# A change to a kernel

A Trainium2 kernel in raw Bass. Each change is traced through the code before it is run; then its result is given, and at the end why.

## The inputs

From the reference program:

~~~python
kernel_name = 'mk_vit_tower_d2_tok_img1024_r4_8b0eca'
~~~

The reference program's inputs, by name, type and shape:

~~~text
x: float32 [2, 5, 128, 128]
L0_tok_W: float32 [320, 256]
L0_tok_gamma: float32 [256]
L0_attn_w_in: float32 [768, 256]
L0_attn_b_in: float32 [768]
L0_attn_w_out: float32 [256, 256]
L0_attn_b_out: float32 [256]
L0_ffn_router_w: float32 [64, 256]
L0_ffn_w_gate: float32 [64, 256, 192]
L0_ffn_w_up: float32 [64, 256, 192]
L0_ffn_w_down: float32 [64, 192, 256]
L0_ffn_ws_gate_up: float32 [256, 384]
L0_ffn_ws_down: float32 [192, 256]
L1_attn_Wqk: float32 [256, 128]
L1_attn_bqk: float32 [128]
L1_attn_Wv: float32 [256, 256]
L1_attn_bv: float32 [256]
L1_attn_gamma: float32 [2, 128]
L1_attn_beta: float32 [2, 128]
L1_attn_rel_emb: float32 [32, 1]
L1_ffn_router_w: float32 [8, 256]
L1_ffn_w1: float32 [8, 1024, 256]
L1_ffn_b1: float32 [8, 1024]
L1_ffn_w2: float32 [8, 256, 1024]
L1_ffn_b2: float32 [8, 256]
~~~

## The kernel

This version passes the check below. Parts that the changes do not touch are left out, as marked.

~~~python
from contextlib import ExitStack
import numpy as np
import concourse.bass as bass
from concourse import mybir
F32 = mybir.dt.float32
BF16 = mybir.dt.bfloat16
I32 = mybir.dt.int32
U32 = mybir.dt.uint32
ALU = mybir.AluOpType
ACT = mybir.ActivationFunctionType
AX_X = mybir.AxisListType.X
P = 128
D = 256
KD = D // P
T = 512
NT = T // P
# ... lines 17 to 23 left out
SCORE_BANKS = 6
ATT_SCALE = 1.0 / HD ** 0.5
E0, K0, F0, CAP = 64, 8, 192, 128
FH = F0 // 2
GU = KD * 2 * F0
DN = 2 * D
RING = 4
BA, BB = 16, 8
# ... lines 32 to 38 stand in the diff
TILES1 = (K1 * T + E1 * (P - 1)) // P
CB = 16
FAR = 1023.0
NOWHERE = 8192.0
NEG = -1e30
C_IDENT, C_EXP0, C_EXP1, C_ROW128 = (i * P for i in range(4))
C_DIAG = 4 * P
C_LOW0 = C_DIAG + 64
# ... lines 47 to 50 left out
C_TILE1 = C_ROW1 + K1
# ... lines 52 to 56 left out
def constants():
# ... lines 58 to 67 left out
    c[:, C_LOW_ROW:C_LOW_ROW + 1] = 1 + K0 * p % P
    c[:, C_HIGH_ROW:C_HIGH_ROW + NT] = K0 * (p + P * np.arange(NT)[None, :]) // P * P
    c[:, C_ROW1:C_ROW1 + K1] = 1 + K1 * p + np.arange(K1)[None, :]
    c[:, C_TILE1:C_TILE1 + NT] = K1 * P * np.arange(NT)
# ... lines 72 to 90 left out
def vit_tower(nc, x_in, tok_w, gamma, consts, counters, buckets, w_in, bq_in, bk_in, bv_in, w_out, b_out,
              router0, gate_up, down, shared_gu, shared_dn, wqk, bqk, wv, bv1, gam1, bet1, rel,
              router1, w1, w2, b1, b2, out):
    rows0 = nc.dram_tensor("rows0", (T, D), F32).ap()
    rows1 = nc.dram_tensor("rows1", (T, D), F32).ap()
    y0 = nc.dram_tensor("y0", (T * K0, D), F32).ap()
    y1 = nc.dram_tensor("y1", (T * K1, D), F32).ap()
    bias_rows = nc.dram_tensor("bias_rows", (P, 2 * P), F32).ap()
    with ExitStack() as ctx:
# ... lines 100 to 103 left out
        ps = [ctx.enter_context(nc.psum_tensor(f"bank{i}", [P, 512], F32)) for i in range(8)]
        w1_sb = sb("w1_sb", [P, E1 * KD * F1])
        w2_sb = sb("w2_sb", [P, E1 * KF * D])
        ring_gu_all = sb("ring_gu_all", [P, RING * GU])
        ring_gu = [ring_gu_all[:, u * GU:(u + 1) * GU] for u in range(RING)]
# ... lines 109 to 116 left out
        wqk_sb = sb("wqk_sb", [P, KD * ZQK])
        wv_sb = sb("wv_sb", [P, KD * D])
        bv1_bc = sb("bv1_bc", [P, D])
        r1_sb = sb("r1_sb", [P, KD * E1])
        z_cols = sb("z_cols", [P, 5])
        b1_sb = sb("b1_sb", [P, E1 * KF])
        bias1 = sb("bias1", [P, P])
        h = sb("h", [P, NT, D])
        a = sb("a", [P, NT, D])
        aT = sb("aT", [P, KD, T])
# ... lines 127 to 132 left out
        def at(start, *dims, parts=P):
            n = int(np.prod(dims))
            v = pool[0:parts, start:start + n]
            if len(dims) == 1:
                return v
            names = "abcd"[:len(dims)]
            return v.rearrange(f"p ({' '.join(names)}) -> p {' '.join(names)}",
                               **{k: d for k, d in zip(names[1:], dims[1:])})
        ident = con[:, C_IDENT:C_IDENT + P]
# ... lines 142 to 152 left out
        q_one = w2_sb[:, E1 * KF * D // 2:].rearrange("p (h t) -> p h t", h=HEADS)
# ... lines 154 to 167 left out
        hot8 = at(5888, K0, E0)
        top8 = sb("top8", [P, NT, 8])
        r_small = sb("r_small", [P, 4 * NT])
        wt8 = sb("wt8", [P, NT, K0])
# ... lines 172 to 178 left out
        mid = at(2560, 512)
        row_f, row_g = at(6656, E0), at(6720, E0)
        sel = at(4608, E0, BB)
        tok0 = sb("tok0", [P, E0], I32)
        row0 = sb("row0", [P, E0], I32)
        sil = at(7168, 2, F0)
        hid = at(7552, 2, F0)
        hidT = hidT_bvec[0:FH, :].rearrange("p (a b) -> p a b", a=2)
# ... lines 187 to 193 stand in the diff
        qz = at(2560, NT, P)
        kz = at(3072, NT, P)
        v1 = at(3584, NT, D)
        sc = at(5632, NT, P)
        pT = at(5120, NT, P)
        m1 = sb("m1", [P, NT])
        s1 = sb("s1", [P, NT])
        i1 = sb("i1", [P, NT])
        lg1 = at(4608, NT, E1)
        mask1 = at(4640, NT * E1 // 2).bitcast(BF16).rearrange("p (i e) -> p i e", i=NT)
        pos1 = at(4672, NT, E1)
        addr1 = at(4704, NT, E1)
        tmp1 = at(4736, NT, E1)
        cnt = at(4768, 4, E1)
        start1 = at(4800, 3, E1)
        hot = at(4832, NT, K1, E1)
        ad = at(4896, NT, K1)
        ww = at(4904, NT, 4)
        oneA1 = at(0, NT * K1 * P // 2).bitcast(BF16).rearrange("p (i k s) -> p i k s", i=NT, k=K1)
        rhsB1 = at(1024, NT * K1 * CB).bitcast(BF16).rearrange("p (n i k s) -> p n i k s", n=2, i=NT, k=K1)
        oneB1 = at(1152, NT, K1, CB)
        mid1 = at(1280, 16, CB)
        sel1 = at(4928, 16, CB)
        tend = at(5472, 16, E1)
        ecol = at(5600, 16)
        idx8 = sb("idx8", [P, NT, 8], U32)
        adr_i = sb("adr_i", [P, NT * K1], I32)
        dga = sb("dga", [P, NT * K1], I32)
# ... lines 222 to 225 left out
        b2_bc = at(6144, E1 * D)
# ... lines 227 to 231 left out
        yb1 = at(3328, 2, D)
        acc_in1 = at(0, NT, K1, D)
        buck_sb = at(3840, 2 * P, parts=BUCKETS + 1)
        rel_sb = sb("rel_sb", [BUCKETS + 1, 1])
        names = """tok_in tokb_in con_in bvec_in attn_in late_in b2_in ffn_in rows0_out zero_set zero_out rows1_out
            bias_mm bias_sb bias_out bias_in fin_out
            tok_mm var_ready std_ready rows_ready T_mm T_sb q_mm k_mm v_mm qcol_ready q0_ready q1_ready k_ready v_ready
            score_mm max_done exp_done hb_ready proj_mm
# ... lines 240 to 246 stand in the diff
            dve_chain""".split()
        s = {n: sem(n) for n in names}
        (tok_in, tokb_in, con_in, bvec_in, attn_in, late_in, b2_in, ffn_in, rows0_out, zero_set, zero_out, rows1_out,
         bias_mm, bias_sb, bias_out, bias_in, fin_out,
         tok_mm, var_ready, std_ready, rows_ready, T_mm, T_sb, q_mm, k_mm, v_mm, qcol_ready, q0_ready, q1_ready, k_ready, v_ready,
         score_mm, max_done, exp_done, hb_ready, proj_mm,
# ... lines 253 to 259 stand in the diff
         dve_chain) = s.values()
        ring_in = [sem(f"ring_in{u}") for u in range(RING)]
        xg_in = [sem(f"xg_in{u}") for u in range(4)]
        y_out = [sem(f"y_out{u}") for u in range(4)]
        take_in = [sem(f"take_in{u}") for u in range(NT)]
        g_in = [sem(f"g_in{u}") for u in range(2)]
        g_out = [sem(f"g_out{u}") for u in range(2)]
        take1_in = [sem(f"take1_in{u}") for u in range(NT)]
        def tile(i):
            return slice(i * P, (i + 1) * P)
        def spread(ap, axis, n):
            v = ap.unsqueeze(axis)
            shape = list(v.shape)
            shape[axis] = n
            return v.broadcast_to(shape)
        def ptr(tensor, start, size=1):
            return tensor[:, bass.ds(start, size)]
# ... lines 277 to 285 stand in the diff
            sp.dma_start(xa, x_in[0:P, :]).then_inc(tok_in, 16)
            sp.dma_start(wa, tok_w[0:P, :]).then_inc(tok_in, 16)
            sp.dma_start(xb, x_in[P:FEAT, :].rearrange("(k p) t -> p k t", p=FB)).then_inc(tokb_in, 16)
            sp.dma_start(wb, tok_w[P:FEAT, :].rearrange("(k p) d -> p k d", p=FB)).then_inc(tokb_in, 16)
            sp.dma_start(win, w_in).then_inc(attn_in, 16)
            sp.dma_start(bvec_bc[:, 0:D], bv_in.partition_broadcast(P)).then_inc(bvec_in, 16)
            sp.dma_start(bvec_bc[:, D:2 * D], b_out.partition_broadcast(P)).then_inc(bvec_in, 16)
            sp.dma_start(wout_sb[:, :], w_out).then_inc(attn_in, 16)
            sp.dma_start(r0_sb[:, :], router0).then_inc(attn_in, 16)
            def load_expert(e, u):
                sp.dma_start(ring_gu[u], gate_up[bass.ds(e, 1), :, :].squeeze(0)).then_inc(ring_in[u], 16)
                sp.dma_start(ring_dn[u][:, :], down[bass.ds(e, 1), :, :].squeeze(0)).then_inc(ring_in[u], 16)
            sp.dma_start(ring_gu[RING - 1], shared_gu).then_inc(ring_in[RING - 1], 16)
            sp.dma_start(ring_dn[RING - 1][:, :], shared_dn).then_inc(ring_in[RING - 1], 16)
            for e in range(RING - 1):
                load_expert(e, e)
            def load_w2(e):
                sp.dma_start(w2_sb[:, e * KF * D:(e + 1) * KF * D], w2[e]).then_inc(ffn_in, 16)
            for e in range(E1):
                sp.dma_start(w1_sb[:, e * KD * F1:(e + 1) * KD * F1], w1[e]).then_inc(ffn_in, 16)
            for e in range(E1 // 2):
                load_w2(e)
            sp.wait_ge(zero_set, 1)
            sp.dma_start(y0.rearrange("(c p) d -> p c d", p=P), spread(zeros, 1, T * K0 // P)).then_inc(zero_out, 16)
            sp.wait_ge(exp_done, HEADS * NT)
            for e in range(E1 // 2, E1):
                load_w2(e)
            sp.wait_ge(s_dn, NT)
            load_expert(RING - 1, RING - 1)
            with sp.Fori(0, E0 // RING - 1) as it:
                for u in range(RING):
                    e = sp.snap(it * RING + u)
                    sp.wait_ge(y_mm, e + 3)
                    load_expert(e + RING, u)
# ... lines 320 to 328 stand in the diff
                sp.dma_start(acc_in1[:, i, :, :], y1[i * P * K1:(i + 1) * P * K1, :].rearrange("(p k) d -> p k d", k=K1)).then_inc(take1_in[i], 16)
            for i in range(NT):
                sp.wait_ge(final_ready, K1 * (i + 1))
                sp.dma_start(out[tile(i), :], h[:, i, :]).then_inc(fin_out, 16)
            sp.wait_ge(fin_out, 16 * NT)
        @block.gpsimd
        def _(pool_e):
            for dst, src in ((wqk_sb[:, :], wqk), (wv_sb[:, :], wv),
                             (bv1_bc[:, :], bv1.partition_broadcast(P)), (r1_sb[:, :], router1),
                             (z_cols[:, 0:1], bqk), (z_cols[:, 1:3], gam1), (z_cols[:, 3:5], bet1),
                             (b1_sb[:, :], b1)):
                pool_e.dma_start(dst, src).then_inc(late_in, 16)
            pool_e.wait_ge(rows_ready, NT)
            pool_e.wait_ge(bvec_in, 16 * 2)
            nc.gpsimd.tensor_tensor(h[:, :, :], h[:, :, :], spread(bvec_bc[:, D:2 * D], 1, NT),
                                    ALU.add).then_inc(hb_ready, 1)
# ... lines 345 to 354 left out
            def scatter(e, u, value):
# ... lines 356 to 359 left out
                pool_e.indirect_dma_start(y0, bass.IndirectOffsetOnAxis(out_ring[:, u:u + 1], 0), yb[:, u, :], None,
                                          bounds_check=T * K0 - 1, oob_is_err=False).then_inc(y_out[u], 16)
# ... lines 362 to 389 left out
            for j in range(TILES1):
# ... lines 391 to 394 left out
                pool_e.indirect_dma_start(y1, bass.IndirectOffsetOnAxis(row1[:, j:j + 1], 0), yb1[:, j % 2, :], None,
                                          bounds_check=T * K1 - 1, oob_is_err=False).then_inc(g_out[j % 2], 16)
        @block.scalar
        def _(act):
            act.dma_start(con[:, :], consts).then_inc(con_in, 16)
            act.dma_start(gamma_bc[:, :], gamma.partition_broadcast(P)).then_inc(con_in, 16)
            for dst, src in ((counts_f, counters), (buck_sb[:, :], buckets), (rel_sb[0:BUCKETS, :], rel)):
                act.dma_start(dst, src).then_inc(con_in, 16)
            act.dma_start(bqk0[:, 0:2], bq_in).then_inc(attn_in, 16)
            act.dma_start(bqk0[:, 2:4], bk_in).then_inc(attn_in, 16)
            def roots(count, tiles):
                act.wait_ge(var_ready, count)
                nc.scalar.activation(std[:, tiles], mv[:, tiles, 1], ACT.Sqrt).then_inc(std_ready, 1)
            all_tiles = slice(0, NT)
            roots(1, all_tiles)
            roots(2, all_tiles)
            act.wait_ge(attn_in, 16 * 5)
            def key_block(c):
                act.wait_ge(k_mm, c + 1)
                nc.scalar.activation(kT[:, c, :], ps[2 + c][:, :], ACT.Identity, bias=bqk0[:, 2 + c:3 + c]).then_inc(k_ready, 1)
# ... lines 415 to 417 left out
            for hd in range(8):
                if hd == 2:
                    key_block(1)
                nc.scalar.activation(q_one[:, 8 + hd, :], ps[1][:, :], ACT.Identity,
                                     scale=con[:, C_HEAD + hd:C_HEAD + hd + 1],
                                     bias=bq_one[:, 1, hd:hd + 1]).then_inc(q1_ready, 1)
            for u in range(NT * PAIRS):
                i, c, hd, bank = head_pair(u)
                act.wait_ge(max_done, u + 1)
                for par in range(2):
                    n = i * HEADS + 8 * c + hd + par
                    scores = ps[bank][:, par * SEQ:(par + 1) * SEQ]
                    nc.scalar.activation(scores, scores, ACT.Exp, scale=ATT_SCALE, bias=nmx[:, n:n + 1],
                                         accum_out=esum[:, n:n + 1]).then_inc(exp_done, 1)
# ... lines 432 to 434 left out
            act.dma_start(bias1[:, :], bass.AP(bias_rows.tensor, P - 1, [[2 * P - 1, P], [1, P]])).then_inc(bias_in, 16)
            roots(3, all_tiles)
# ... lines 437 to 441 left out
            for i in range(NT):
                nc.scalar.activation(pr[:, i, :], lg[:, i, :], ACT.Exp, bias=r_small[:, i:i + 1],
                                     accum_out=r_small[:, NT + i:NT + i + 1]).then_inc(soft_done, 1)
# ... lines 445 to 451 left out
            def shared_silu(i):
# ... lines 453 to 455 left out
                nc.scalar.activation(sil[:, i % 2, :], ps[i % 2][:, 0:F0], ACT.Silu).then_inc(s_silu, 1)
# ... lines 457 to 474 left out
            def silu(e, par):
                act.wait_ge(gu_mm, e + 3)
                act.wait_ge(hid_done, e + 1)
                nc.scalar.activation(sil[:, par, :], ps[par][:, 0:F0], ACT.Silu).then_inc(silu_done, 1)
            def turned(e, par):
                act.wait_ge(hT_mm, e + 3)
                act.wait_ge(y_mm, e + 1)
                nc.scalar.activation(hidT[:, par, :], ps[2 + par][0:FH, 0:D], ACT.Copy).then_inc(hT_sb, 1)
            silu(0, 0)
            with act.Fori(0, E0 // 4 - 1) as it:
                for u in range(4):
                    e = act.snap(it * 4 + u + 1)
                    turned(e - 1, u % 2)
                    silu(e, (u + 1) % 2)
            for e in range(E0 - 3, E0):
# ... lines 490 to 518 stand in the diff
            def gelu(j, par):
                act.wait_ge(g_b1, j + 1)
                act.wait_ge(g_y, j + 1)
                for n in range(2):
                    act.wait_ge(g_hT, 2 * j + n + 3)
                    for q in range(KF // 2):
                        f = n * (KF // 2) + q
                        ins = nc.scalar.activation(hT1[:, f, :], ps[2 + n][:, tile(q)], ACT.Gelu,
                                                   bias=b1j[:, par, f:f + 1])
# ... lines 528 to 535 left out
        def _(pe):
            def turn(count, i, bank, src):
                pe.wait_ge(rows_ready, count)
                for k in range(KD):
                    ins = nc.tensor.transpose(ps[bank][:, tile(k)], src[:, i, tile(k)], ident)
                ins.then_inc(T_mm, 1)
# ... lines 542 to 549 left out
            for i in range(NT):
                turn(i + 1, i, 4 + i, a)
            pe.wait_ge(T_sb, NT)
            pe.wait_ge(attn_in, 16 * 5)
            for c in range(KD):
                for which, done in ((0, q_mm), (1, k_mm)):
                    for k in range(KD):
                        lo = which * D + c * P
                        ins = nc.tensor.matmul(ps[2 * which + c][:, :], win[:, k, lo:lo + P], aT[:, k, :],
# ... lines 559 to 564 left out
            def values(i):
# ... lines 566 to 569 left out
                for k in range(KD):
                    ins = nc.tensor.matmul(ps[i % 2][:, 0:D], aT[:, k, tile(i)], win[:, k, 2 * D:3 * D],
                                           start=(k == 0), stop=(k == KD - 1))
                ins.then_inc(v_mm, 1)
            def project(i):
                pe.wait_ge(T_sb, NT + i + 1)
# ... lines 576 to 579 left out
            for u in range(NT * PAIRS):
                i, c, hd, bank = head_pair(u)
# ... lines 582 to 589 left out
                for par in range(2):
                    ins = nc.tensor.matmul(ps[bank][:, par * SEQ:(par + 1) * SEQ], q_one[:, 8 * c + hd + par, tile(i)],
# ... lines 592 to 595 left out
                if u >= PAIRS and u % PAIRS == 5:
                    turn(NT + i, i - 1, 0, opt)
                if u >= PAIRS and u % PAIRS == 7:
                    project(i - 1)
            turn(2 * NT, NT - 1, 0, opt)
            project(NT - 1)
            def logits(i):
                pe.wait_ge(T_sb, 2 * NT + i + 1)
                for k in range(KD):
                    ins = nc.tensor.matmul(ps[4 + i][:, 0:E0], aT[:, k, tile(i)],
                                           r0_sb[:, k * E0:(k + 1) * E0], start=(k == 0), stop=(k == KD - 1))
                ins.then_inc(log0_mm, 1)
            for i in range(NT):
                turn(2 * NT + i + 1, i, i, a)
# ... lines 610 to 612 left out
            def shared(i):
# ... lines 614 to 617 left out
                for k in range(KD):
                    ins = nc.tensor.matmul(ps[i % 2][:, 0:2 * F0], aT[:, k, tile(i)],
                                           ring_gu[u][:, k * 2 * F0:(k + 1) * 2 * F0], start=(k == 0), stop=(k == KD - 1))
                ins.then_inc(s_gu, 1)
            def shared_down(i):
                par, u = i % 2, RING - 1
                pe.wait_ge(s_hid, i + 1)
                for k in range(2):
                    ins = nc.tensor.transpose(ps[2][0:FH, tile(k)],
                                              hid[:, par, k * FH:(k + 1) * FH], ident)
# ... lines 628 to 635 left out
            def positions(bank, m, width, done, wanted):
                pe.wait_ge(wanted, 1)
                for i in range(NT):
                    for b in range(i + 1):
                        ins = nc.tensor.matmul(ps[bank][:, i * width:(i + 1) * width], upper if b == i else ones,
# ... lines 641 to 677 left out
            def turn_x(e, u, turn_no):
                pe.wait_ge(xg_in[u], 16 * turn_no)
                pe.wait_ge(xT_sb, e + 1)
                for k in range(KD):
                    ins = nc.tensor.transpose(ps[6 + u % 2][:, tile(k)], xg[:, u, tile(k)], ident)
# ... lines 683 to 691 left out
            def turn_h(e, u):
                pe.wait_ge(hid_done, e + 3)
                pe.wait_ge(hT_sb, e + 1)
                for k in range(2):
                    ins = nc.tensor.transpose(ps[2 + u % 2][0:FH, tile(k)], hid[:, u % 2, k * FH:(k + 1) * FH], ident)
# ... lines 697 to 712 left out
                    turn_h(e - 1, v)
                    gate_up_mm(e, (v + 1) % 4, it + (v + 1) // 4 + 1)
                    down_mm(e - 1, v)
            for e in range(E0 - 3, E0):
                if e + 1 < E0:
                    turn_x(e + 1, (e + 1) % 4, (e + 1) // 4 + 1)
                turn_h(e - 1, (e - 1) % 4)
                gate_up_mm(e, e % 4, e // 4 + 1)
# ... lines 721 to 757 stand in the diff
            positions(5, mask1, E1, pos1_mm, mask1_ready)
            pe.wait_ge(hot1_ready, 1)
            for n in range(NT * K1):
                i, k = divmod(n, K1)
                for part in range(2):
                    ins = nc.tensor.matmul(ps[6][:, 0:CB], oneA1[:, i, k, :], rhsB1[:, part, i, k, :],
                                           start=(n + part == 0), stop=(n == NT * K1 - 1 and part == 1))
            ins.then_inc(disp1_mm, 1)
# ... lines 766 to 769 left out
            pe.wait_ge(ffn_in, 16 * 2 * E1)
            for done, credit in ((g_xT, 2), (g_h1, 4), (g_hT, 2), (g_y, 1)):
                pe.sem_inc(done, credit)
            def turn_x1(j, par, turn_no):
                pe.wait_ge(g_in[par], 16 * turn_no)
                pe.wait_ge(g_xTs, j + 1)
                for k in range(KD):
                    ins = nc.tensor.transpose(ps[6 + par][:, tile(k)], xg1[:, par, tile(k)], ident)
                ins.then_inc(g_xT, 1)
            def expert_of(j):
                return pe.value_load(tile_e[0:1, bass.ds(j, 1)], min_val=0, max_val=E1 - 1)
# ... lines 781 to 798 left out
            def turn_h1(j):
                for n in range(2):
                    pe.wait_ge(g_h1s, 2 * j + n + 3)
                    pe.wait_ge(g_gelu, 2 * j + n + 1)
                    for q in range(KF // 2):
                        f = n * (KF // 2) + q
                        ins = nc.tensor.transpose(ps[2 + n][:, tile(q)], h1s[:, tile(f)], ident)
# ... lines 806 to 825 left out
        def _(dve):
            count = [0]
            def link(ins):
                count[0] += 1
                ins.then_inc(dve_chain, 1)
                dve.wait_ge(dve_chain, count[0])
# ... lines 832 to 834 left out
            def stats_of(i, src):
                return V.bn_stats(stats[:, i, :], src)
            def variances(tiles):
                for i in range(tiles.start, tiles.stop):
                    ins = V.bn_aggr(mv[:, i, :], stats[:, i, :])
                link(ins)
                V.tensor_scalar(mv[:, tiles, 1], mv[:, tiles, 1], EPS, None, ALU.add).then_inc(var_ready, 1)
            def reciprocals(count, tiles):
                dve.wait_ge(std_ready, count)
                link(V.reciprocal(rstd[:, tiles], std[:, tiles]))
            def normed(i):
                V.tensor_scalar(a[:, i, :], h[:, i, :], mv[:, i, 0:1], rstd[:, i:i + 1],
                                ALU.subtract, ALU.mult).then_inc(rows_ready, 1)
            def turned(count, i, bank, dst):
                dve.wait_ge(T_mm, count)
                V.tensor_copy(dst[:, :, tile(i)], ps[bank][:, 0:KD * P].rearrange("p (k t) -> p k t", k=KD)).then_inc(T_sb, 1)
            all_tiles = slice(0, NT)
            for i in range(NT):
                dve.wait_ge(tok_mm, i + 1)
                ins = stats_of(i, ps[i][:, 0:D])
            link(ins)
            variances(all_tiles)
            dve.wait_ge(con_in, 16 * 5)
            for i in range(NT):
                V.scalar_tensor_tensor(h[:, i, :], ps[i][:, 0:D], mv[:, i, 0:1], gamma_bc[:, :], ALU.subtract, ALU.mult)
            reciprocals(1, all_tiles)
            for i in range(NT):
                link(V.tensor_scalar(h[:, i, :], h[:, i, :], rstd[:, i:i + 1], None, ALU.mult))
                ins = stats_of(i, h[:, i, :])
            link(ins)
            variances(all_tiles)
# ... lines 866 to 877 left out
            def one_head(hd):
                V.tensor_scalar(q_one[:, hd, :], ps[0][:, :], con[:, C_HEAD + hd:C_HEAD + hd + 1],
                                bq_one[:, 0, hd:hd + 1], ALU.mult, ALU.add).then_inc(q0_ready, 1)
# ... lines 881 to 883 left out
            V.tensor_scalar(small[:, 0:2 * P], ps[7][:, 0:2 * P], float(ZQK) ** 0.5, None, ALU.mult).then_inc(bias_sb, 1)
            dve.wait_ge(bvec_in, 16 * 2)
            def values(i):
                dve.wait_ge(v_mm, i + 1)
                V.tensor_tensor(v0[:, i, :], ps[i % 2][:, 0:D], bvec_bc[:, 0:D], ALU.add).then_inc(v_ready, 1)
            def attended(i):
# ... lines 890 to 893 left out
                V.tensor_tensor(opt[:, i, :].rearrange("p (h d) -> p h d", h=HEADS),
                                v0[:, i, :].rearrange("p (h d) -> p h d", h=HEADS),
                                spread(erec[:, cols], 2, HD), ALU.mult).then_inc(rows_ready, 1)
# ... lines 897 to 902 left out
            for u in range(NT * PAIRS):
                i, c, hd, bank = head_pair(u)
# ... lines 905 to 907 left out
                V.tensor_scalar(nmx[:, n:n + 2], mx[:, n:n + 2], -ATT_SCALE, None, ALU.mult).then_inc(max_done, 1)
# ... lines 909 to 936 left out
            V.tensor_scalar(r_small[:, 0:NT], top8[:, :, 0], -1.0, None, ALU.mult).then_inc(nmax_ready, 1)
# ... lines 938 to 941 left out
            link(V.scalar_tensor_tensor(kept, pos, float(CAP), mask, ALU.is_lt, ALU.mult))
            link(V.scalar_tensor_tensor(t1, pos, FAR, kept, ALU.subtract, ALU.mult))
            link(V.tensor_scalar(slot_i[:, :].rearrange("p (i e) -> p i e", i=NT), t1, FAR, None, ALU.add))
# ... lines 945 to 951 left out
            def digits(i):
# ... lines 953 to 960 left out
                V.scalar_tensor_tensor(rhsB[:, i % 2, 0, :, :].rearrange("p g (e b) -> p (g e) b", b=BB),
                                       spread(rank[:, i, :], 2, BB), con[:, C_LOW_ROW:C_LOW_ROW + 1],
                                       oneB[:, i % 2, :, :], ALU.add, ALU.mult).then_inc(low_ready, 1)
            def shared_hidden(i):
# ... lines 965 to 967 left out
                V.tensor_tensor(hid[:, i % 2, :], ps[i % 2][:, F0:2 * F0], sil[:, i % 2, :], ALU.mult).then_inc(s_hid, 1)
            def shared_sum(i):
                dve.wait_ge(s_dn, i + 1)
                V.tensor_tensor(h[:, i, :], ps[4 + i % 2][:, 0:D], h[:, i, :], ALU.add).then_inc(s_res, 1)
# ... lines 972 to 975 left out
            V.tensor_tensor(mid.rearrange("p (g c) -> p g c", g=8), ps[7][:, :].rearrange("p (g c) -> p g c", g=8),
                            spread(con[:, C_DIAG:C_DIAG + 64], 1, 8), ALU.mult).then_inc(mid_ready, 1)
            dve.wait_ge(soft_done, NT)
            V.tensor_tensor(wt, pr, mask, ALU.mult)
            dve.wait_ge(slot_mm, 1)
            link(V.tensor_tensor(sel, ps[6][:, :].rearrange("p (e b) -> p e b", b=BB),
                                 spread(con[:, C_LOW0:C_LOW0 + BB], 1, E0), ALU.mult))
            link(V.tensor_reduce(row_f, sel, AX_X, ALU.add))
# ... lines 984 to 986 left out
            def empty_nowhere(row, f, g):
                link(V.tensor_scalar(g, f, 0.0, NOWHERE + 1, ALU.is_equal, ALU.mult))
                return V.scalar_tensor_tensor(row, f, -1.0, g, ALU.add, ALU.add)
# ... lines 990 to 1003 left out
            def hidden(e, par):
                dve.wait_ge(silu_done, e + 1)
                dve.wait_ge(hT_mm, e + 1)
                V.tensor_tensor(hid[:, par, :], ps[par][:, F0:2 * F0], sil[:, par, :], ALU.mult).then_inc(hid_done, 1)
# ... lines 1008 to 1012 left out
            def weights(i):
                one = slice(i, i + 1)
                link(V.tensor_tensor(hot8, spread(con[:, C_IOTA16:C_IOTA16 + K0], 2, E0), spread(rank[:, i, :], 1, K0), ALU.is_equal))
                link(V.tensor_tensor(hot8, hot8, spread(wt[:, i, :], 1, K0), ALU.mult))
                V.reciprocal(r_small[:, 2 * NT + i:2 * NT + i + 1], r_small[:, NT + i:NT + i + 1])
                link(V.tensor_reduce(wt8[:, i, :], hot8, AX_X, ALU.add))
                link(V.tensor_scalar(wt8[:, i, :], wt8[:, i, :], r_small[:, 2 * NT + i:2 * NT + i + 1], None, ALU.mult))
                link(V.tensor_reduce(r_small[:, 3 * NT + i:3 * NT + i + 1], wt8[:, i, :], AX_X, ALU.add))
                link(V.reciprocal(r_small[:, 2 * NT + i:2 * NT + i + 1], r_small[:, 3 * NT + i:3 * NT + i + 1]))
                link(V.tensor_scalar(wt8[:, i, :], wt8[:, i, :], r_small[:, 2 * NT + i:2 * NT + i + 1], None, ALU.mult))
# ... lines 1023 to 1037 left out
            for e in range(E0 - 3, E0):
                if e + 1 < E0:
                    copy_x(e + 1, (e + 1) % 2)
                hidden(e, e % 2)
                copy_y(e - 1, (e - 1) % 4, (e - 1) // 4)
            copy_y(E0 - 1, 3, E0 // 4 - 1)
            for i in range(2, NT):
                weights(i)
# ... lines 1046 to 1108 stand in the diff
            V.tensor_tensor(mask1, hot[:, :, 0, :], hot[:, :, 1, :], ALU.add).then_inc(mask1_ready, 1)
            dve.wait_ge(ex1_done, NT)
            link(V.reciprocal(ww[:, :, 3:4], ww[:, :, K1:K1 + 1]))
            link(V.tensor_tensor(ww[:, :, 0:K1], ww[:, :, 0:K1], ww[:, :, 3:4].broadcast_to([P, NT, K1]), ALU.mult))
            dve.wait_ge(pos1_mm, 1)
            link(V.tensor_copy(cnt[:, 0, :], ps[5][:, NT * E1:(NT + 1) * E1]))
            link(V.tensor_scalar(cnt[:, 1, :], cnt[:, 0, :], 0.0, None, ALU.is_gt))
            for m in range(1, NT):
                link(V.scalar_tensor_tensor(cnt[:, 1, :], cnt[:, 0, :], float(m * P), cnt[:, 1, :], ALU.is_gt, ALU.add))
            link(V.tensor_copy(start1[:, 0, :], cnt[:, 1, :]))
            for n, step in enumerate((1, 2, 4)):
                src, dst = start1[:, n % 2, :], start1[:, (n + 1) % 2, :]
                V.tensor_copy(dst[:, 0:step], src[:, 0:step])
                link(V.tensor_tensor(dst[:, step:E1], src[:, step:E1], src[:, 0:E1 - step], ALU.add))
            last = start1[:, 1, :]
            link(V.tensor_scalar(last, last, float(P), None, ALU.mult))
            link(V.scalar_tensor_tensor(start1[:, 2, :], cnt[:, 1, :], -float(P), last, ALU.mult, ALU.add))
            pos_1 = ps[5][:, 0:NT * E1].rearrange("p (i e) -> p i e", i=NT)
            link(V.tensor_tensor(addr1, pos_1, spread(start1[:, 2, :], 1, NT), ALU.add))
            for k in range(K1):
                link(V.tensor_tensor(tmp1, hot[:, :, k, :], addr1, ALU.mult))
                link(V.tensor_reduce(ad[:, :, k], tmp1, AX_X, ALU.add))
            link(V.tensor_copy(adr_i[:, :].rearrange("p (i k) -> p i k", k=K1), ad))
            link(V.tensor_scalar(dga[:, :], adr_i[:, :], 4, None, ALU.logical_shift_right))
            link(V.tensor_copy(ad, dga[:, :].rearrange("p (i k) -> p i k", k=K1)))
            link(V.tensor_tensor(oneA1.rearrange("p i k s -> p (i k) s"), spread(con[:, C_ROW128:C_ROW128 + P], 1, NT * K1),
                                 spread(ad.rearrange("p i k -> p (i k)"), 2, P), ALU.is_equal))
            link(V.tensor_scalar(dga[:, :], adr_i[:, :], CB - 1, None, ALU.bitwise_and))
            link(V.tensor_copy(ad, dga[:, :].rearrange("p (i k) -> p i k", k=K1)))
            link(V.tensor_tensor(oneB1.rearrange("p i k s -> p (i k) s"), spread(con[:, C_IOTA16:C_IOTA16 + CB], 1, NT * K1),
                                 spread(ad.rearrange("p i k -> p (i k)"), 2, CB), ALU.is_equal))
            for k in range(K1):
                V.tensor_scalar(rhsB1[:, 0, :, k, :], oneB1[:, :, k, :], con[:, C_ROW1 + k:C_ROW1 + k + 1], None, ALU.mult)
            V.tensor_tensor(rhsB1[:, 1, :, :, :].rearrange("p i k s -> p i (k s)"), oneB1.rearrange("p i k s -> p i (k s)"),
                            spread(con[:, C_TILE1:C_TILE1 + NT], 2, K1 * CB), ALU.mult).then_inc(hot1_ready, 1)
            link(V.tensor_tensor(tend, spread(last, 1, 16), spread(con[:, C_128J:C_128J + 16], 2, E1), ALU.is_le))
            link(V.tensor_reduce(ecol, tend, AX_X, ALU.add))
            link(V.tensor_scalar(tile_e[:, :], ecol, float(E1 - 1), None, ALU.min))
            dve.wait_ge(disp1_mm, 1)
            V.tensor_tensor(mid1, spread(ps[6][:, 0:CB], 1, 16), spread(con[:, C_TILE:C_TILE + 16], 2, CB),
                            ALU.mult).then_inc(mid1_ready, 1)
            dve.wait_ge(slot1_mm, 1)
            link(V.tensor_tensor(sel1, ps[7][:, 0:16 * CB].rearrange("p (g b) -> p g b", b=CB),
                                 spread(con[:, C_LOW1:C_LOW1 + CB], 1, 16), ALU.mult))
            link(V.tensor_reduce(row1_f, sel1, AX_X, ALU.add))
# ... lines 1154 to 1157 left out
            dve.wait_ge(b2_in, 16)
            for done, credit in ((g_xTs, 2), (g_h1s, 2), (g_ysb, 2)):
                dve.sem_inc(done, credit)
            def expert_of(j):
                return dve.value_load(tile_e[0:1, bass.ds(j, 1)], min_val=0, max_val=E1 - 1)
# ... lines 1163 to 1166 left out
            def hidden1(j, par, first=False):
# ... lines 1168 to 1170 left out
                V.tensor_scalar(b1j[:, par, :], ptr(b1_sb, e * KF, KF), 1.0, None, ALU.mult).then_inc(g_b1, 1)
# ... lines 1172 to 1175 left out
            def copy_y1(j, par, turn_no):
# ... lines 1177 to 1180 left out
                V.scalar_tensor_tensor(yb1[:, par, :], ps[4 + par][:, 0:D], 1.0, ptr(b2_bc, e * D, D),
                                       ALU.mult, ALU.add).then_inc(g_ysb, 1)
# ... lines 1183 to 1201 left out
            for n in range(NT * K1):
                i, k = divmod(n, K1)
# ... lines 1204 to 1206 left out
                V.scalar_tensor_tensor(h[:, i, :], acc_in1[:, i, k, :], ww[:, i, k:k + 1], h[:, i, :],
                                       ALU.mult, ALU.add).then_inc(final_ready, 1)
# ... lines 1209 to 1243 left out
~~~

## The check

Each version is built for the chip and then run in the instruction-level simulator with its race detector on. The run must end, and the outputs must be finite and agree with the reference within bounds. A version can fail by a data race, a semaphore race, a deadlock, NaN or inf, wrong values, a read of memory that it has not written, or a refusal by the build. The simulator fills memory that was never written with NaN and refuses most reads of bytes that still belong to an earlier tile.

## Change 1, to the kernel above

~~~diff
--- before.py
+++ after.py
@@ -32,7 +32,6 @@
 ZQK = 128
 L1_SCALE = D ** -0.5
 BUCKETS, MAX_DISTANCE = 32, 128
-STEPS = 11
 LAG = 6
 E1, K1, F1 = 8, 2, 1024
 KF = F1 // P
@@ -187,7 +186,7 @@
         xg = at(0, 4, D)
         xTs = at(1024, 2, KD, P)
         yb = at(1536, 4, D)
-        acc_in = [at(0, K0, D), ring_gu_all[:, 0:K0 * D].rearrange("p (k d) -> p k d", k=K0)]
+        acc_in = [at(0, K0, D), ring_gu_all[:, 0:K0 * D].rearrange("p (k d) -> p k d", k=K0), at(2048, K0, D), at(4096, K0, D)]
         idx_ring = sb("idx_ring", [P, 4], I32)
         out_ring = sb("out_ring", [P, 4], I32)
         z = at(2048, NT, P)
@@ -240,7 +239,7 @@
             log0_mm nmax_ready soft_done mask_ready pos_mm maskT_mm maskT_sb rank_mm digits_ready rhs_ready low_ready disp_mm mid_ready
             slot_mm slots_ready rows_to_ready wt_ready s_gu s_silu s_hid s_hT s_hTs s_dn s_res
             xT_mm xT_sb gu_mm silu_done hid_done hT_mm hT_sb y_mm y_sb idx_ready gathers out_ready scatters
-            h2_ready z_mm z_ready qk1_ready v1_mm vb_ready v1_ready sim_mm nm_ready p_done p_T
+            h2_ready scored o_added z_mm z_ready qk1_ready v1_mm vb_ready v1_ready sim_mm nm_ready p_done p_T
             pT_ready o_mm
             log1_mm nm1_ready ex1_done mask1_ready pos1_mm hot1_ready disp1_mm mid1_ready slot1_mm
             slots1_ready rows1_to_ready g_xT g_xTs g_h1 g_h1s g_hT g_gelu g_y g_ysb g_b1 final_ready
@@ -253,7 +252,7 @@
          log0_mm, nmax_ready, soft_done, mask_ready, pos_mm, maskT_mm, maskT_sb, rank_mm, digits_ready, rhs_ready, low_ready, disp_mm, mid_ready,
          slot_mm, slots_ready, rows_to_ready, wt_ready, s_gu, s_silu, s_hid, s_hT, s_hTs, s_dn, s_res,
          xT_mm, xT_sb, gu_mm, silu_done, hid_done, hT_mm, hT_sb, y_mm, y_sb, idx_ready, gathers, out_ready, scatters,
-         h2_ready, z_mm, z_ready, qk1_ready, v1_mm, vb_ready, v1_ready, sim_mm, nm_ready, p_done, p_T,
+         h2_ready, scored, o_added, z_mm, z_ready, qk1_ready, v1_mm, vb_ready, v1_ready, sim_mm, nm_ready, p_done, p_T,
          pT_ready, o_mm,
          log1_mm, nm1_ready, ex1_done, mask1_ready, pos1_mm, hot1_ready, disp1_mm, mid1_ready, slot1_mm,
          slots1_ready, rows1_to_ready, g_xT, g_xTs, g_h1, g_h1s, g_hT, g_gelu, g_y, g_ysb, g_b1, final_ready,
@@ -277,9 +276,9 @@
         def head_pair(u):
             i, g = divmod(u, PAIRS)
             return i, g % 2, 2 * (g // 2), 2 + u % SCORE_BANKS
-        chain = sorted((K0 * (i + 1) + 2 * j, i, j) for i in range(NT) for j in range(STEPS))
-        def nth(i, j, steps):
-            return 1 + [(x, y) for _, x, y in chain if y in steps].index((i, j))
+        adds = [(i, k) for _, i, k in sorted((K0 // 2 * i + k, i, k) for i in range(NT) for k in range(K0))]
+        def added(i, k):
+            return 1 + adds.index((i, k))
         block = ctx.enter_context(nc.Block())
         @block.sync
         def _(sp):
@@ -320,9 +319,9 @@
             for u in range(RING):
                 sp.wait_ge(y_out[u], 16 * (E0 // RING))
             for i in range(NT):
-                if i >= 2:
-                    sp.wait_ge(h2_ready, K0 * (i - 1))
-                sp.dma_start(acc_in[i % 2], y0[i * P * K0:(i + 1) * P * K0, :].rearrange("(p k) d -> p k d", k=K0)).then_inc(take_in[i], 16)
+                if i == 3:
+                    sp.wait_ge(wt_ready, 1)
+                sp.dma_start(acc_in[i], y0[i * P * K0:(i + 1) * P * K0, :].rearrange("(p k) d -> p k d", k=K0)).then_inc(take_in[i], 16)
             for u in range(2):
                 sp.wait_ge(g_out[u], 16 * ((TILES1 + 1 - u) // 2))
             for i in range(NT):
@@ -490,29 +489,24 @@
                 turned(e - 1, (e - 1) % 2)
                 silu(e, e % 2)
             turned(E0 - 1, (E0 - 1) % 2)
-            for _, i, j in chain:
+            act.wait_ge(wt_ready, 1)
+            act.dma_start(b2_bc, b2.partition_broadcast(P)).then_inc(b2_in, 16)
+            roots(4, all_tiles)
+            for i in range(NT):
+                act.wait_ge(z_mm, i + 1)
+                nc.scalar.activation(z[:, i, :], ps[2 + i % 2][:, 0:P], ACT.Silu, bias=z_cols[:, 0:1]).then_inc(z_ready, 1)
+                act.wait_ge(vb_ready, i + 1)
+                nc.scalar.activation(v1[:, i, :], v1[:, i, :], ACT.Silu).then_inc(v1_ready, 1)
+            for i in range(NT):
                 one = slice(i, i + 1)
-                if j == 1:
-                    roots(3 + nth(i, 0, (0, 6)), one)
-                elif j == 3:
-                    act.wait_ge(z_mm, i + 1)
-                    nc.scalar.activation(z[:, i, :], ps[4][:, 0:P], ACT.Silu, bias=z_cols[:, 0:1]).then_inc(z_ready, 1)
-                elif j == 4:
-                    act.wait_ge(vb_ready, i + 1)
-                    nc.scalar.activation(v1[:, i, :], v1[:, i, :], ACT.Silu).then_inc(v1_ready, 1)
-                elif j == 5:
-                    act.wait_ge(nm_ready, i + 1)
-                    nc.scalar.activation(sc[:, i, :], sc[:, i, :], ACT.Exp, bias=m1[:, one],
-                                         accum_out=s1[:, one]).then_inc(p_done, 1)
-                elif j == 7:
-                    roots(3 + nth(i, 6, (0, 6)), one)
-                elif j == 10:
-                    act.wait_ge(nm1_ready, i + 1)
-                    nc.scalar.activation(ww[:, i, 0:K1], top8[:, i, 0:K1], ACT.Exp, bias=m1[:, one],
-                                         accum_out=ww[:, i, K1:K1 + 1]).then_inc(ex1_done, 1)
-                if i == 1 and j == 0:
-                    act.wait_ge(wt_ready, 1)
-                    act.dma_start(b2_bc, b2.partition_broadcast(P)).then_inc(b2_in, 16)
+                act.wait_ge(nm_ready, i + 1)
+                nc.scalar.activation(sc[:, i, :], sc[:, i, :], ACT.Exp, bias=m1[:, one],
+                                     accum_out=s1[:, one]).then_inc(p_done, 1)
+            roots(5, all_tiles)
+            act.wait_ge(nm1_ready, 1)
+            for i in range(NT):
+                nc.scalar.activation(ww[:, i, 0:K1], top8[:, i, 0:K1], ACT.Exp, bias=m1[:, i:i + 1],
+                                     accum_out=ww[:, i, K1:K1 + 1]).then_inc(ex1_done, 1)
             act.wait_ge(rows_ready, 5 * NT)
             act.dma_start(rows1.rearrange("(i p) d -> p i d", p=P), a[:, :, :]).then_inc(rows1_out, 16)
             act.sem_inc(g_gelu, 2)
@@ -721,37 +715,59 @@
                 down_mm(e - 1, (e - 1) % 4)
             turn_h(E0 - 1, 3)
             down_mm(E0 - 1, 3)
-            for _, i, j in chain:
-                if j == 2:
-                    turn(3 * NT + nth(i, 1, (1, 7)), i, 0, a)
-                elif j == 3:
-                    pe.wait_ge(T_sb, 3 * NT + nth(i, 2, (2, 8)))
-                    for k in range(KD):
-                        ins = nc.tensor.matmul(ps[4][:, 0:P], wqk_sb[:, tile(k)], aT[:, k, tile(i)],
-                                               start=(k == 0), stop=(k == KD - 1))
-                    ins.then_inc(z_mm, 1)
-                    for k in range(KD):
-                        ins = nc.tensor.matmul(ps[1][:, 0:D], aT[:, k, tile(i)], wv_sb[:, k * D:(k + 1) * D],
-                                               start=(k == 0), stop=(k == KD - 1))
-                    ins.then_inc(v1_mm, 1)
-                elif j == 4:
-                    pe.wait_ge(qk1_ready, 2 * (i + 1))
-                    nc.tensor.matmul(ps[5][:, 0:P], qz[:, i, :], kz[:, i, :], start=True, stop=True).then_inc(sim_mm, 1)
-                elif j == 5:
-                    pe.wait_ge(p_done, i + 1)
-                    nc.tensor.transpose(ps[2][:, 0:P], sc[:, i, :], ident).then_inc(p_T, 1)
-                elif j == 6:
-                    pe.wait_ge(pT_ready, i + 1)
-                    pe.wait_ge(v1_ready, i + 1)
-                    nc.tensor.matmul(ps[3][:, 0:D], pT[:, i, :], v1[:, i, :], start=True, stop=True).then_inc(o_mm, 1)
-                elif j == 8:
-                    turn(3 * NT + nth(i, 7, (1, 7)), i, 6, a)
-                elif j == 9:
-                    pe.wait_ge(T_sb, 3 * NT + nth(i, 8, (2, 8)))
-                    for k in range(KD):
-                        ins = nc.tensor.matmul(ps[7][:, 0:E1], aT[:, k, tile(i)],
-                                               r1_sb[:, k * E1:(k + 1) * E1], start=(k == 0), stop=(k == KD - 1))
-                    ins.then_inc(log1_mm, 1)
+            def turn1(n, i, bank):
+                if i >= 2:
+                    pe.wait_ge(T_sb, n * NT + i - 1)
+                turn(n * NT + i + 1, i, bank, a)
+            def sims(i):
+                pe.wait_ge(qk1_ready, 2 * (i + 1))
+                if i >= 2:
+                    pe.wait_ge(scored, i - 1)
+                nc.tensor.matmul(ps[6 + i % 2][:, 0:P], qz[:, i, :], kz[:, i, :], start=True, stop=True).then_inc(sim_mm, 1)
+            def attend(i):
+                pe.wait_ge(pT_ready, i + 1)
+                pe.wait_ge(v1_ready, i + 1)
+                if i >= 2:
+                    pe.wait_ge(o_added, i - 1)
+                nc.tensor.matmul(ps[2 + i % 2][:, 0:D], pT[:, i, :], v1[:, i, :], start=True, stop=True).then_inc(o_mm, 1)
+            turn1(3, 0, 0)
+            for i in range(NT):
+                b = i % 2
+                if i + 1 < NT:
+                    turn1(3, i + 1, 1 - b)
+                pe.wait_ge(T_sb, 3 * NT + i + 1)
+                if i >= 2:
+                    pe.wait_ge(z_ready, i - 1)
+                for k in range(KD):
+                    ins = nc.tensor.matmul(ps[2 + b][:, 0:P], wqk_sb[:, tile(k)], aT[:, k, tile(i)],
+                                           start=(k == 0), stop=(k == KD - 1))
+                ins.then_inc(z_mm, 1)
+                if i >= 2:
+                    pe.wait_ge(vb_ready, i - 1)
+                for k in range(KD):
+                    ins = nc.tensor.matmul(ps[4 + b][:, 0:D], aT[:, k, tile(i)], wv_sb[:, k * D:(k + 1) * D],
+                                           start=(k == 0), stop=(k == KD - 1))
+                ins.then_inc(v1_mm, 1)
+                if i:
+                    sims(i - 1)
+            sims(NT - 1)
+            for i in range(NT):
+                pe.wait_ge(p_done, i + 1)
+                if i >= 2:
+                    pe.wait_ge(pT_ready, i - 1)
+                nc.tensor.transpose(ps[i % 2][:, 0:P], sc[:, i, :], ident).then_inc(p_T, 1)
+                if i:
+                    attend(i - 1)
+            attend(NT - 1)
+            turn1(4, 0, 4)
+            for i in range(NT):
+                if i + 1 < NT:
+                    turn1(4, i + 1, 5 - i % 2)
+                pe.wait_ge(T_sb, 4 * NT + i + 1)
+                for k in range(KD):
+                    ins = nc.tensor.matmul(ps[7][:, i * E1:(i + 1) * E1], aT[:, k, tile(i)],
+                                           r1_sb[:, k * E1:(k + 1) * E1], start=(k == 0), stop=(k == KD - 1))
+            ins.then_inc(log1_mm, 1)
             pe.wait_ge(mask1_ready, 1)
             for b in range(NT):
                 nc.tensor.matmul(ps[5][:, NT * E1:(NT + 1) * E1], ones, mask1[:, b, :], start=(b == 0), stop=(b == NT - 1))
@@ -1046,63 +1062,69 @@
             dve.sem_inc(wt_ready, 1)
             dve.wait_ge(late_in, 16 * 8)
             dve.wait_ge(bias_in, 16)
-            def add_choice(i, k):
-                dve.wait_ge(take_in[i], 16)
-                if k:
-                    dve.wait_ge(h2_ready, i * K0 + k)
-                V.scalar_tensor_tensor(h[:, i, :], acc_in[i % 2][:, k, :], wt8[:, i, k:k + 1], h[:, i, :],
+            for i, k in adds:
+                if k == 0:
+                    dve.wait_ge(take_in[i], 16)
+                else:
+                    dve.wait_ge(h2_ready, added(i, k - 1))
+                V.scalar_tensor_tensor(h[:, i, :], acc_in[i][:, k, :], wt8[:, i, k:k + 1], h[:, i, :],
                                        ALU.mult, ALU.add).then_inc(h2_ready, 1)
-            def step(i, n):
+            def normed_and_turned(n, banks):
+                variances(all_tiles)
+                reciprocals(n + 1, all_tiles)
+                for i in range(NT):
+                    normed(i)
+                for i in range(NT):
+                    turned(n * NT + i + 1, i, banks + i % 2, aT)
+            for i in range(NT):
+                dve.wait_ge(h2_ready, added(i, K0 - 1))
+                ins = stats_of(i, h[:, i, :])
+            link(ins)
+            normed_and_turned(3, 0)
+            def score(i):
                 one = slice(i, i + 1)
-                if n == 0:
-                    dve.wait_ge(h2_ready, K0 * (i + 1))
-                    link(stats_of(i, h[:, i, :]))
-                    variances(one)
-                elif n == 1:
-                    reciprocals(3 + nth(i, 0, (0, 6)), one)
-                    normed(i)
-                elif n == 2:
-                    turned(3 * NT + nth(i, 2, (2, 8)), i, 0, aT)
-                elif n == 3:
-                    dve.wait_ge(z_ready, i + 1)
-                    for m, dst in enumerate((qz, kz)):
-                        V.tensor_scalar(dst[:, i, :], z[:, i, :], z_cols[:, 1 + m:2 + m], z_cols[:, 3 + m:4 + m],
-                                        ALU.mult, ALU.add).then_inc(qk1_ready, 1)
-                    dve.wait_ge(v1_mm, i + 1)
-                    V.tensor_tensor(v1[:, i, :], ps[1][:, 0:D], bv1_bc[:, :], ALU.add).then_inc(vb_ready, 1)
-                elif n == 4:
-                    dve.wait_ge(sim_mm, i + 1)
-                    link(V.scalar_tensor_tensor(sc[:, i, :], ps[5][:, 0:P], L1_SCALE, bias1[:, :], ALU.mult, ALU.add))
-                    link(V.tensor_reduce(s1[:, one], sc[:, i, :], AX_X, ALU.max))
-                    V.tensor_scalar(m1[:, one], s1[:, one], -1.0, None, ALU.mult).then_inc(nm_ready, 1)
-                elif n == 5:
-                    dve.wait_ge(p_done, i + 1)
-                    V.reciprocal(i1[:, one], s1[:, one])
-                    dve.wait_ge(p_T, i + 1)
-                    V.tensor_copy(pT[:, i, :], ps[2][:, 0:P]).then_inc(pT_ready, 1)
-                elif n == 6:
-                    dve.wait_ge(pT_ready, i + 1)
-                    dve.wait_ge(o_mm, i + 1)
-                    link(V.scalar_tensor_tensor(h[:, i, :], ps[3][:, 0:D], i1[:, one], h[:, i, :], ALU.mult, ALU.add))
-                    link(stats_of(i, h[:, i, :]))
-                    variances(one)
-                elif n == 7:
-                    reciprocals(3 + nth(i, 6, (0, 6)), one)
-                    normed(i)
-                elif n == 8:
-                    turned(3 * NT + nth(i, 8, (2, 8)), i, 6, aT)
-                elif n == 9:
-                    dve.wait_ge(log1_mm, i + 1)
-                    link(V.tensor_copy(lg1[:, i, :], ps[7][:, 0:E1]))
-                    link(V.max(top8[:, i, :], lg1[:, i, :]))
-                    V.tensor_scalar(m1[:, one], top8[:, i, 0:1], -1.0, None, ALU.mult).then_inc(nm1_ready, 1)
-                    link(V.max_index(idx8[:, i, :], top8[:, i, :], lg1[:, i, :]))
-            added = 0
-            for when, i, j in chain:
-                while added < min(when, NT * K0):
-                    add_choice(added // K0, added % K0)
-                    added += 1
-                step(i, j)
+                dve.wait_ge(sim_mm, i + 1)
+                V.scalar_tensor_tensor(sc[:, i, :], ps[6 + i % 2][:, 0:P], L1_SCALE, bias1[:, :],
+                                       ALU.mult, ALU.add).then_inc(scored, 1)
+                dve.wait_ge(scored, i + 1)
+                link(V.tensor_reduce(s1[:, one], sc[:, i, :], AX_X, ALU.max))
+                V.tensor_scalar(m1[:, one], s1[:, one], -1.0, None, ALU.mult).then_inc(nm_ready, 1)
+            for i in range(NT):
+                dve.wait_ge(z_ready, i + 1)
+                for m, dst in enumerate((qz, kz)):
+                    V.tensor_scalar(dst[:, i, :], z[:, i, :], z_cols[:, 1 + m:2 + m], z_cols[:, 3 + m:4 + m],
+                                    ALU.mult, ALU.add).then_inc(qk1_ready, 1)
+                dve.wait_ge(v1_mm, i + 1)
+                V.tensor_tensor(v1[:, i, :], ps[4 + i % 2][:, 0:D], bv1_bc[:, :], ALU.add).then_inc(vb_ready, 1)
+                if i:
+                    score(i - 1)
+            score(NT - 1)
+            def add_attention(i):
+                dve.wait_ge(o_mm, i + 1)
+                V.scalar_tensor_tensor(h[:, i, :], ps[2 + i % 2][:, 0:D], i1[:, i:i + 1], h[:, i, :],
+                                       ALU.mult, ALU.add).then_inc(o_added, 1)
+            for i in range(NT):
+                dve.wait_ge(p_done, i + 1)
+                link(V.reciprocal(i1[:, i:i + 1], s1[:, i:i + 1]))
+                dve.wait_ge(p_T, i + 1)
+                V.tensor_copy(pT[:, i, :], ps[i % 2][:, 0:P]).then_inc(pT_ready, 1)
+                if i:
+                    add_attention(i - 1)
+            add_attention(NT - 1)
+            for i in range(NT):
+                dve.wait_ge(o_added, i + 1)
+                ins = stats_of(i, h[:, i, :])
+            link(ins)
+            normed_and_turned(4, 4)
+            dve.wait_ge(log1_mm, 1)
+            link(V.tensor_copy(lg1.rearrange("p i e -> p (i e)"), ps[7][:, 0:NT * E1]))
+            for i in range(NT):
+                ins = V.max(top8[:, i, :], lg1[:, i, :])
+            link(ins)
+            V.tensor_scalar(m1[:, :], top8[:, :, 0], -1.0, None, ALU.mult).then_inc(nm1_ready, 1)
+            for i in range(NT):
+                ins = V.max_index(idx8[:, i, :], top8[:, i, :], lg1[:, i, :])
+            link(ins)
             link(V.tensor_copy(ad, idx8[:, :, 0:K1]))
             link(V.tensor_tensor(hot.rearrange("p i k e -> p (i k) e"), spread(con[:, C_IOTA16:C_IOTA16 + E1], 1, NT * K1),
                                  spread(ad.rearrange("p i k -> p (i k)"), 2, E1), ALU.is_equal))
~~~

### Trace

1. Hunks in order.
 - `STEPS` is removed.
 - `acc_in` grows from two buffers to four, adding `at(2048, K0, D)` and `at(4096, K0, D)`.
 - Semaphores `scored` and `o_added` are added in both the name string and the unpacking.
 - `chain`/`nth` become `adds`/`added`.
 - SP: the `h2_ready` wait before the loads goes; `wt_ready` is awaited before load 3; each load targets `acc_in[i]`.
 - ACT: the interleaved steps become phases: `b2_bc` load, `roots(4)`, four silu pairs on banks 2/3 and `v1`, four exps, `roots(5)`, four exps into `ww`.
 - PE: phases `turn1`, z and v1 matmuls, `sims`, `attend`, second turns, router logits in bank 7. Banks: 0/1 turns, 2/3 z, 4/5 v1, 6/7 scores.
 - DVE: the adds, `normed_and_turned(3, 0)`, `score`, `add_attention`, `normed_and_turned(4, 4)`, batched logits.

2. Names. `"h2_ready scored o_added z_mm"` stands in the same position in the string and in the tuple, so the unpacking stays aligned. `STEPS`, `chain` and `nth` have no remaining printed use.

3. Buffers. K0*D = 2048, so `acc_in[0]` is 0..2048, `acc_in[2]` is 2048..4096, and `acc_in[3]` is 4096..6144. `b2_bc` starts at 6144, so they only touch. `hot8` is 5888..6400 and overlaps `acc_in[3]`. Can load 3 overwrite it while `weights(3)` uses it? SP runs `sp.wait_ge(wt_ready, 1)` first, and every op of `weights` on `hot8` is linked before `dve.sem_inc(wt_ready, 1)`. That pair is ordered. Load 2 has no such wait. It covers 2048..4096, and `weights` also reads `rank` and `wt`, whose placement is in the omitted lines 154 to 167. Nothing printed puts them there, so this stays open and is not counted.

4. The adds. Keys are 4i+k. Tile 0 has keys 0..7, tile 1 has 4..11, tile 2 has 8..15, tile 3 has 12..19. The sequence starts (0,0), (0,1), (0,2), (0,3), (0,4), (1,0). For (0,1) the wait is `added(0,0)` = 1. For (1,1) the list runs (0,4), (1,0), (0,5), (1,1), and the wait is `added(1,0)` = 6. The last entry is (3,7), number 32. Every wait names an earlier DVE op, so the engine cannot block itself here. The statistics wait for `added(i, K0 - 1)` on all four tiles, so all `acc_in` reads finish before z, qz, kz or v1 reuse those bytes.

5. Counts at entry. Three earlier rounds of four turns leave T_mm, T_sb and rows_ready at 12, and var_ready and std_ready at 3. `normed_and_turned(3, 0)` raises var_ready to 4; ACT's `roots(4, all_tiles)` answers with std_ready 4; `reciprocals(n + 1, ...)` waits for 4. The four `normed` calls raise rows_ready to 16. These agree.

6. ACT before that point. It waits for `wt_ready`, which DVE raises before the adds, issues the `b2` load, then waits for var_ready 4. No circle forms there.

7. DVE after `normed`. The loop is `turned(n * NT + i + 1, i, banks + i % 2, aT)`, which waits T_mm >= 13, 14, 15, 16 in turn. All four must pass before the function returns. Only afterwards does DVE reach the loop with `dve.wait_ge(z_ready, i + 1)` and `.then_inc(qk1_ready, 1)`.

8. PE against it, by hand.
 - Before the loop: `turn1(3, 0, 0)` waits rows_ready 13 and makes T_mm 13. DVE copies bank 0, T_sb 13.
 - Trip i=0, b=0: `turn1(3, 1, 1)` makes T_mm 14; DVE copies, T_sb 14. PE waits T_sb 13, multiplies into banks 2 and 4. z_mm 1, v1_mm 1. `if i:` is false.
 - Trip i=1, b=1: `turn1(3, 2, 0)` waits T_sb >= 12+2-1 = 13, passes, T_mm 15. DVE copies, T_sb 15, then stands at T_mm >= 16. PE waits T_sb 14, multiplies into banks 3 and 5. z_mm 2, v1_mm 2. Now `if i: sims(i - 1)` calls `sims(0)`.
 - `sims(0)` begins with `pe.wait_ge(qk1_ready, 2 * (i + 1))`, that is qk1_ready >= 2.

9. Can qk1_ready reach 2 at that moment? The only printed increments stand in the DVE loop over z, after `normed_and_turned(3, 0)` returns. That function is still held at `turned(16, 3, 1, aT)`, which wants T_mm 16. T_mm 16 comes from `turn1(3, 3, 0 or 1)` for tile 3, issued at the head of trip i=2: `turn1(3, i + 1, 1 - b)` with i=2. PE cannot reach trip 2 before `sims(0)` in trip 1 passes its wait.

10. Could another engine break the circle? ACT handles z_mm 1 and makes z_ready 1, then waits `vb_ready` 1. That too comes from DVE after the turned loop. ACT stops there. SP is past its `acc_in` loads and waits for later `g_out` values. No other printed code raises T_mm or qk1_ready at this stage.

11. Is T_mm perhaps one higher than counted? The printed turns are `turn(i + 1, ...)` four times, `turn(NT + i, ...)` for u%PAIRS==5 three times plus `turn(2 * NT, ...)`, and `turn(2 * NT + i + 1, ...)` four times: 12. The rows are numbered to match, and the previous code counted on from 3*NT as well. The DVE count of 16 therefore names tile 3's turn exactly. Bank timing does not help either: each queue waits in program order, and the circle is the same on every schedule.

12. Remaining places, briefly.
 - `attend(i)` for i >= 2 waits `o_added` i-1; DVE issues `add_attention(i - 1)` one trip behind, after pT of tile i. PE's transpose of tile i precedes `attend(i - 1)`, so the two orders match.
 - The second turn phase has no interposed wait on post-loop DVE work: `turn1(4, i + 1, ...)` and the logits need only T_sb, so it drains.
 - Logits write disjoint columns of bank 7, each group closed before the next opens. As the Trainium skill's PSUM page says, a first matmul clears bits over the bank but not data, so finished groups keep their values.
 - Bank 2/3 reuse by z for i >= 2 is guarded by `z_ready` i-1, bank 4/5 by `vb_ready`, bank 6/7 by `scored`.

13. Weighing. The circle of steps 7 to 9 is certain: DVE waits for PE's fourth turn, PE waits for DVE's first qk pair. The open question of step 3 rests on omitted lines and is only possible. The forecast is a deadlock, in which PE stops at `sims(0)`, DVE at T_mm 16 and ACT at vb_ready 1.

Verdict before the run: it deadlocks (chance of passing: 3 in 100).

### Result

The version deadlocked.

~~~text
DeadlockException: Deadlock detected!
simulate(): machine quiescent with 34 timeline(s) still parked — deadlock:
  core 0 I-1451: parked on SemWait { wait: SyncWait { sync_type: semaphore, id: 178, ant_name: Some("qk1_ready"), wait_mode: sem_ge_imm, wait_value: Some(2), wait_reg: None }, receive_overhead_ns: 29 }
  core 0 I-164: parked on SemWait { wait: SyncWait { sync_type: semaphore, id: 228, ant_name: Some("g_out0"), wait_mode: sem_ge_imm, wait_value: Some(128), wait_reg: None }, receive_overhead_ns: 0 }
  core 0 I-2913: parked on SemWait { wait: SyncWait { sync_type: semaphore, id: 121, ant_name: Some("T_mm"), wait_mode: sem_ge_imm, wait_value: Some(16), wait_reg: None }, receive_overhead_ns: 7 }
[cut]
~~~

## Trying a fix

Steps 8 and 9 found this circle: `qk1_ready` 2 is PE in `sims(0)`, `T_mm` 16 is DVE in `turned` for tile 3, and `g_out0` 128 is SP downstream; the rest is cut. The repair must put `sims(0)` after the fourth turn.

~~~diff
--- before.py
+++ after.py
@@ -749,6 +749,7 @@
                                            start=(k == 0), stop=(k == KD - 1))
                 ins.then_inc(v1_mm, 1)
-                if i:
-                    sims(i - 1)
+                if i >= 2:
+                    sims(i - 2)
+            sims(NT - 2)
             sims(NT - 1)
             for i in range(NT):
~~~

`turn1(3, 3, 1)` heads trip 2, so `T_mm` reaches 16 before `sims(0)`. DVE's `score(0)` then waits for a product whose needs, `z_ready` 1, `vb_ready` 1 and `qk1_ready` 2, all come from before it. Trip 3 and the two trailing calls drain likewise, with `scored` still guarding banks 6 and 7. What remains is a hidden second fault, chiefly load 2 over data that omitted lines place; a pass is the likelier outcome. Chance of passing: 84 in 100.

The patched version passed the check.

The run confirms the order: with `sims(0)` behind the fourth turn the phase drains and the outputs agree; it was not run on a chip. The patch cures the fault. The try's "must" is too strong: by the code, DVE could instead raise tile 0's two `qk1_ready` counts before its wait for the fourth turn. The patch also moves `sims(1)` from trip 2 to trip 3, which the circle did not require, so tile 1's scores now stand behind trip 3's products instead of straight behind trip 2's. The clean run reports nothing on load 2 against the unseen placements, which does not settle the chip.

## Why change 1 failed

The case turns on waits in program-ordered queues: if a signal is raised only after an engine has finished a whole phase, no other engine may wait for it before supplying that phase's last input. The rule follows from the code. The Trainium skill's debugging page lists an unsatisfiable set of semaphore waits as a cause of hangs, so a chip would likely hang too. Before the change both engines walked the same sorted `chain`, one step of one tile at a time.

The trace in hindsight. The forecast was right, for the right cause. Steps 7 to 9 decide it and hold. Step 12's "need only T_sb" leaves out the `rows_ready` wait inside `turn`; DVE meets it with the four `normed` calls before its first copy, so that phase still drains, as the patched version shows. Step 4's "Every wait names an earlier DVE op" holds for the `h2_ready` waits only; the `take_in` waits name SP's loads, which wait for nothing that the adds raise. Step 3 left open load 2 over 2048..4096 against unseen `rank` and `wt`; the patched version keeps that load, and the simulator reported nothing, which does not settle the chip.

To carry over. When interleaved per-tile steps become phases, compare each engine's whole order: if one engine finishes all tiles of a phase before signalling, the other must not wait for that signal before issuing the phase's last tile.
